# A change to a kernel

A Trainium2 kernel in Tile for eight cores. Each change is traced through the code before it is run; then its result is given, and at the end why.

## The inputs

From the reference program:

~~~python
kernel_name = 'mk_prb_d1_jaxref_r8_487780'
_drawn_inputs = setup_float32
def setup_float32(seed: int=0):
    np.random.seed(seed)
    _w = jnp.asarray
    def _L0_attn_setup():
        import jax, jax.numpy as jnp
        import numpy as np
        B, S, H = (2, 1024, 128)
        NUM_HEADS = 16
        HEAD_DIM = H // NUM_HEADS
        KERNEL = 7
        DILATION = 1
        SCALE = 1.0 / np.sqrt(HEAD_DIM)
        key = jax.random.key(0)
        ks = jax.random.split(key, 9)
        init = 0.02
        return {'hidden_states': jax.random.normal(ks[0], (B, S, H), dtype=jnp.float32), 'w_q': jax.random.normal(ks[1], (H, H), dtype=jnp.float32) * init, 'b_q': jnp.zeros((H,), dtype=jnp.float32), 'w_k': jax.random.normal(ks[2], (H, H), dtype=jnp.float32) * init, 'b_k': jnp.zeros((H,), dtype=jnp.float32), 'w_v': jax.random.normal(ks[3], (H, H), dtype=jnp.float32) * init, 'b_v': jnp.zeros((H,), dtype=jnp.float32), 'w_o': jax.random.normal(ks[4], (H, H), dtype=jnp.float32) * init, 'b_o': jnp.zeros((H,), dtype=jnp.float32)}
    _L0_attn_in = _L0_attn_setup()
    def _L0_ffn_setup():
        import jax, jax.numpy as jnp
        import numpy as np
        E = 8
        K = 2
        R = 64
        ALPHA = 128.0
        SCALING = ALPHA / R
        key = jax.random.key(0)
        k0, k1, k2, k3 = jax.random.split(key, 4)
        B, S, D = (4, 512, 128)
        x = jax.random.normal(k0, (B, S, D), jnp.float32)
        Wg = jax.random.normal(k1, (E, D), jnp.float32) * 0.02
        bg = jnp.zeros((E,), jnp.float32)
        W1 = jax.random.normal(k2, (E, R, D), jnp.float32) * (1.0 / np.sqrt(D))
        W2 = jax.random.normal(k3, (E, D, R), jnp.float32) * 0.02
        return {'x': x, 'Wg': Wg, 'bg': bg, 'W1': W1, 'W2': W2}
    _L0_ffn_in = _L0_ffn_setup()
    _d = {'L0_attn_hidden_states': _L0_attn_in['hidden_states'], 'L0_attn_w_q': _L0_attn_in['w_q'], 'L0_attn_b_q': _L0_attn_in['b_q'], 'L0_attn_w_k': _L0_attn_in['w_k'], 'L0_attn_b_k': _L0_attn_in['b_k'], 'L0_attn_w_v': _L0_attn_in['w_v'], 'L0_attn_b_v': _L0_attn_in['b_v'], 'L0_attn_w_o': _L0_attn_in['w_o'], 'L0_attn_b_o': _L0_attn_in['b_o'], 'L0_ffn_Wg': _L0_ffn_in['Wg'], 'L0_ffn_bg': _L0_ffn_in['bg'], 'L0_ffn_W1': _L0_ffn_in['W1'], 'L0_ffn_W2': _L0_ffn_in['W2']}
    _x0 = _d['L0_attn_hidden_states']
    _d['L0_attn_hidden_states'] = jax.random.normal(jax.random.fold_in(jax.random.key(0), 1), (16, 512, 128), dtype=_x0.dtype)
    del _x0
    return _d
def setup_float32(seed=0):
    import zlib
    import numpy as np
    out = dict(_drawn_inputs(seed))
    spreads = {'L0_attn_b_q': (0.0, 0.8),
     'L0_attn_b_k': (0.0, 0.8),
     'L0_attn_b_v': (0.0, 0.333),
     'L0_attn_b_o': (0.0, 0.1),
     'L0_ffn_bg': (0.0, 0.1)}
    factors = {'L0_attn_w_q': 8.0, 'L0_attn_w_k': 8.0, 'L0_attn_w_v': 2.969}
    for name, (base, spread) in spreads.items():
        noise = np.random.default_rng([zlib.crc32(name.encode()), seed]).standard_normal(out[name].shape)
        drawn = base * np.exp(spread * noise) if base else spread * noise
        out[name] = jnp.asarray(drawn.astype(out[name].dtype))
    for name, factor in factors.items():
        out[name] = (out[name] * factor).astype(out[name].dtype)
    return out
def setup_inputs():
    return {k: jnp.asarray(v).astype(jnp.bfloat16) for k, v in setup_float32(0).items()}
~~~

## The kernel

This version passes the check below.

~~~python
import ml_dtypes
import numpy as np
import concourse.bass as bass
from concourse import mybir
from concourse.libnrt import (
    PhysicalAddress,
    get_dma_mask_from_physical,
    logical_to_physical_core_id,
)
P = 128
J = 8
H = 16
D = 8
NO = 7
E = 8
NC = 4
BF = mybir.dt.bfloat16
F32 = mybir.dt.float32
ALU = mybir.AluOpType
ACT = mybir.ActivationFunctionType
AX = mybir.AxisListType
EPS = 1e-5
NEG = -1e30
SCALING = 2.0
def input_shard_spec():
    return {"L0_attn_hidden_states": (("core_a", "core_b", "hbm"), None, None)}
def _consts():
    c = np.zeros((P, 2 * P + 2 * 3 * 3 * H), np.float32)
    c[:, :P] = np.eye(P)
    for h in range(H):
        for d in range(D):
            c[h * D + d, P + d * H + h] = 1.0
    left = np.zeros((P, 3, 3, H), np.float32)
    right = np.zeros((P, 3, 3, H), np.float32)
    for j in range(3):
        for o in range(3):
            if j + o < 3:
                left[[0, 64], j, o] = NEG
            if j + o >= 2:
                right[[63, 127], j, o] = NEG
    c[:, 2 * P:2 * P + 144] = left.reshape(P, 144)
    c[:, 2 * P + 144:] = right.reshape(P, 144)
    return c.astype(ml_dtypes.bfloat16)
def _shifts(ap, n):
    dims = [list(d) for d in ap.ap]
    return bass.AP(ap.tensor, ap.offset, [dims[0], [P, n]] + dims[1:])
def kernel(tc, ins, outs):
    nc = tc.nc
    cst_d = nc.inline_tensor(_consts(), name="own_consts")
    with (
        tc.tile_pool(name="w", bufs=1) as wp,
        tc.tile_pool(name="wk", bufs=3) as wk,
        tc.tile_pool(name="dr", bufs=1, space=bass.MemoryType.DRAM) as dp,
        tc.tile_pool(name="ps", bufs=4, space=bass.MemoryType.PSUM) as pb,
        tc.tile_pool(name="psc", bufs=2, space=bass.MemoryType.PSUM) as psc,
        tc.tile_pool(name="pso", bufs=2, space=bass.MemoryType.PSUM) as pso,
    ):
        gth = [wp.tile([P, 8, 2 * P], BF, name=f"gth{k}") for k in range(4)]
        with tc.collective(replica_groups=[list(range(8))], shared_outs=[g[:] for g in gth], sems=4) as cc:
            with tc.manual_schedule():
                _body(tc, nc, ins, outs[0], cst_d, cc, gth, wp, wk, dp, pb, psc, pso)
def _body(tc, nc, ins, out_d, cst_d, cc, gth, wp, wk, dp, pb, psc, pso):
    V, S, G, T, SP = nc.vector, nc.scalar, nc.gpsimd, nc.tensor, nc.sync
    x_tok = ins["L0_attn_hidden_states"][:, :, :].flatten_outer_dims().rearrange("(p j) f -> p j f", j=J)
    out_tok = out_d[:, :, :].flatten_outer_dims().rearrange("(r p j) f -> r p j f", r=8, j=J)
    def tile(shape, dtype, name):
        return wp.tile(shape, dtype, name=name)
    xt = tile([P, J, P], BF, "xt")
    SP.dma_start(out=xt[:, 0:4], in_=x_tok[:, 0:4])
    SP.dma_start(out=xt[:, 4:8], in_=x_tok[:, 4:8])
    cst = tile([P, 2 * P + 288], BF, "cst")
    SP.dma_start(out=cst[:], in_=cst_d[:, :])
    ident = cst[:, 0:P]
    perm = cst[:, P:2 * P]
    mask_l = cst[:, 2 * P:2 * P + 144].rearrange("p (j o h) -> p j o h", j=3, o=3)
    mask_r = cst[:, 2 * P + 144:2 * P + 288].rearrange("p (j o h) -> p j o h", j=3, o=3)
    wraw = tile([P, 3, P], BF, "wraw")
    SP.dma_start(out=wraw[:, 0], in_=ins["L0_attn_w_k"][:, :])
    SP.dma_start(out=wraw[:, 1], in_=ins["L0_attn_w_q"][:, :])
    SP.dma_start(out=wraw[:, 2], in_=ins["L0_attn_w_v"][:, :])
    w1n = tile([P, NC, P], BF, "w1n")
    SP.dma_start(out=w1n[:], in_=ins["L0_ffn_W1"][:, :, :].flatten_outer_dims().rearrange("(p c) d -> p c d", c=NC))
    w2n = tile([P, E, 64], BF, "w2n")
    SP.dma_start(out=w2n[:], in_=ins["L0_ffn_W2"][:, :, :].rearrange("e d r -> d e r"))
    wo = tile([P, P], BF, "wo")
    SP.dma_start(out=wo[:], in_=ins["L0_attn_w_o"][:, :])
    bqb = tile([P, P], BF, "bqb")
    G.dma_start(out=bqb[:], in_=ins["L0_attn_b_q"][None, :].to_broadcast([P, P]))
    wg = tile([E, P], BF, "wg")
    G.dma_start(out=wg[:], in_=ins["L0_ffn_Wg"][:, :])
    bg = tile([1, E], BF, "bg")
    G.dma_start(out=bg[:], in_=ins["L0_ffn_bg"][None, :])
    bv = tile([P, 1], BF, "bv")
    G.dma_start(out=bv[:], in_=ins["L0_attn_b_v"][:, None])
    bo = tile([1, P], BF, "bo")
    G.dma_start(out=bo[:], in_=ins["L0_attn_b_o"][None, :])
    S.preload_act_table_set("natural_log_exp_and_others")
    heat = tile([P, 512], BF, "heat")
    V.memset(heat[:], 0.0)
    ones = tile([1, P], BF, "ones")
    V.memset(ones[:], 1.0)
    xnT = tile([P, J, 130], BF, "xnT")
    V.memset(xnT[:, 5:8, 0:1], 0.0)
    V.memset(xnT[:, 0:3, 129:130], 0.0)
    hot = pso.tile([P, 512], F32, name="hot", tag="po")
    def keep_warm(n):
        for _ in range(n):
            T.matmul(hot[:], lhsT=heat[:, 0:P], rhs=heat[:], start=True, stop=True)
    wall = tile([P, 3, D, H], BF, "wall")
    for t in range(3):
        G.tensor_copy(out=wall[:, t], in_=wraw[:, t].rearrange("p (h d) -> p d h", d=D))
    wk_, wq_, wv_ = (wall[:, t].rearrange("p d h -> p (d h)") for t in range(3))
    bqp_t = tile([P, D, H], BF, "bqp")
    G.tensor_copy(out=bqp_t[:], in_=bqb[:].rearrange("p (h d) -> p d h", d=D))
    bqp = bqp_t[:].rearrange("p d h -> p (d h)")
    st = tile([P, J, 6], F32, "st")
    rstd = tile([P, J], F32, "rstd")
    mean = tile([P, J], F32, "mean")
    nb = tile([P, J], F32, "nb")
    dif = tile([P, J], F32, "dif")
    var = tile([P, J], F32, "var")
    lnv = tile([P, J], F32, "lnv")
    xn = tile([P, J, P], BF, "xn")
    def half(k):
        return slice(4 * k, 4 * k + 4)
    def bn(j):
        V.bn_stats(out=st[:, j], in_=xt[:, j])
    def ln_a(k):
        s = half(k)
        V.tensor_tensor(out=dif[:, s], in0=st[:, s, 1], in1=st[:, s, 4], op=ALU.subtract)
        V.scalar_tensor_tensor(out=var[:, s], in0=st[:, s, 2], scalar=P * EPS, in1=st[:, s, 5],
                               op0=ALU.add, op1=ALU.add)
    def ln_b(k):
        s = half(k)
        V.scalar_tensor_tensor(out=lnv[:, s], in0=dif[:, s], scalar=32.0, in1=dif[:, s], op0=ALU.mult, op1=ALU.mult)
        V.scalar_tensor_tensor(out=mean[:, s], in0=dif[:, s], scalar=-0.5, in1=st[:, s, 1], op0=ALU.mult, op1=ALU.add)
    def ln_c(k):
        s = half(k)
        V.tensor_tensor(out=var[:, s], in0=var[:, s], in1=lnv[:, s], op=ALU.add)
        S.activation(out=lnv[:, s], in_=var[:, s], func=ACT.Ln, scale=1.0 / P)
        S.activation(out=rstd[:, s], in_=lnv[:, s], func=ACT.Exp, scale=-0.5)
    def apply(j):
        V.tensor_scalar(out=xn[:, j], in0=xt[:, j], scalar1=mean[:, j:j + 1], scalar2=rstd[:, j:j + 1],
                        op0=ALU.subtract, op1=ALU.mult)
    def sapply(j):
        V.scalar_tensor_tensor(out=nb[:, j:j + 1], in0=mean[:, j:j + 1], scalar=-1.0, in1=rstd[:, j:j + 1],
                               op0=ALU.mult, op1=ALU.mult)
        S.activation(out=xn[:, j], in_=xt[:, j], func=ACT.Identity, scale=rstd[:, j:j + 1], bias=nb[:, j:j + 1])
    def big(shape, dtype, name):
        return pb.tile(shape, dtype, name=name, tag="big")
    def xpose(k, js):
        pt = big([P, 4, P], BF, "ptx")
        for j in js:
            T.transpose(pt[:, j], xn[:, 4 * k + j], ident)
        S.copy(out=xnT[:, half(k), 1:129], in_=pt[:])
    wgt = tile([P, E], BF, "wgt")
    w1t = tile([P, NC, P], BF, "w1t")
    w2t = tile([P, NC, P], BF, "w2t")
    wop = tile([P, P], BF, "wop")
    crow = tile([1, P], BF, "crow")
    def weights_g():
        pt = psc.tile([P, E], BF, name="ptg", tag="sc")
        T.transpose(pt[:], wg[:], cst[0:E, 0:E])
        S.copy(out=wgt[:], in_=pt[:])
    def weights_1():
        pt = big([P, NC, P], BF, "pt1")
        for c in range(NC):
            T.transpose(pt[:, c], w1n[:, c], ident)
        S.copy(out=w1t[:], in_=pt[:])
    def weights_2():
        pt = big([P, NC, P], BF, "pt2")
        for c in range(NC):
            T.transpose(pt[:, c], w2n[:].rearrange("d e r -> d (e r)").rearrange("d (p c) -> d c p", c=NC)[:, c], ident)
        S.mul(w2t[:], pt[:], SCALING)
    def weights_o():
        pw = big([P, 2, P], F32, "pw")
        T.matmul(pw[:, 0], lhsT=perm, rhs=wo[:], start=True, stop=False, skip_group_check=True)
        T.matmul(pw[0:1, 1], lhsT=bv[:], rhs=wo[:], start=False, stop=False, skip_group_check=True)
        T.matmul(pw[0:1, 1], lhsT=ones[:, 0:1], rhs=bo[:], start=False, stop=True, skip_group_check=True)
        S.copy(out=wop[:], in_=pw[:, 0])
        S.copy(out=crow[:], in_=pw[0:1, 1])
    kk = tile([P, 14, P], BF, "kk")
    vv = tile([P, 14, P], BF, "vv")
    qq = tile([P, J, P], BF, "qq")
    def win(w):
        j = w - 3
        if j < 0:
            return xnT[:, j + 8, 0:128]
        if j > 7:
            return xnT[:, j - 8, 2:130]
        return xnT[:, j, 1:129]
    def vcopy(out, in_):
        V.tensor_copy(out=out, in_=in_)
    def scopy(out, in_):
        S.copy(out=out, in_=in_)
    def proj(dst, w, wins, ev):
        ps = big([P, 4, P], F32, "ps")
        n = len(wins)
        for i, x in enumerate(wins):
            T.matmul(ps[:, i], lhsT=win(x), rhs=w, start=True, stop=True)
        ev(out=dst[:, wins[0]:wins[0] + n], in_=ps[:, 0:n])
    def query_v(k):
        ps = big([P, 4, P], F32, "psq")
        for i in range(4):
            T.matmul(ps[:, i], lhsT=win(4 * k + i + 3), rhs=wq_, start=True, stop=True)
        V.tensor_tensor(out=qq[:, half(k)], in0=ps[:], in1=bqp.unsqueeze(1).to_broadcast([P, 4, P]), op=ALU.add)
    def query_s(k):
        ps = big([P, 4, P], F32, "psq")
        T.matmul(ps[:], lhsT=ones[:], rhs=bqp[0:1].unsqueeze(1).to_broadcast([1, 4, P]), start=True, stop=False,
                 skip_group_check=True)
        for i in range(4):
            T.matmul(ps[:, i], lhsT=win(4 * k + i + 3), rhs=wq_, start=False, stop=True, skip_group_check=True)
        S.copy(out=qq[:, half(k)], in_=ps[:])
    plg = pso.tile([P, J, E], F32, name="plg", tag="po")
    def logits(k):
        if k == 0:
            T.matmul(plg[:], lhsT=ones[:], rhs=bg[:].unsqueeze(1).to_broadcast([1, J, E]), start=True, stop=False,
                     skip_group_check=True)
        for j in range(4 * k, 4 * k + 4):
            T.matmul(plg[:, j], lhsT=win(j + 3), rhs=wgt[:], start=False, stop=True, skip_group_check=True)
    m8 = tile([P, J, E], F32, "m8")
    df = tile([P, J, 1], F32, "df")
    g1 = tile([P, J, 1], F32, "g1")
    ge1 = tile([P, J, E], F32, "ge1")
    ge2 = tile([P, J, E], F32, "ge2")
    gu = tile([P, J, E], F32, "gu")
    gate = tile([P, E, J], BF, "gate")
    m1, m2 = m8[:, :, 0:1], m8[:, :, 1:2]
    def bc(a):
        return a.to_broadcast([P, J, E])
    def top():
        for j in range(J):
            V.max(out=m8[:, j], in_=plg[:, j])
    def gates_a():
        V.tensor_tensor(out=df[:], in0=m2, in1=m1, op=ALU.subtract)
        V.tensor_tensor(out=ge1[:], in0=plg[:], in1=bc(m1), op=ALU.is_ge)
        V.tensor_tensor(out=ge2[:], in0=plg[:], in1=bc(m2), op=ALU.is_ge)
        S.activation(out=df[:], in_=df[:], func=ACT.Exp)
        S.activation(out=df[:], in_=df[:], func=ACT.Ln, bias=1.0)
        S.activation(out=g1[:], in_=df[:], func=ACT.Exp, scale=-1.0)
    def gates_b():
        V.scalar_tensor_tensor(out=gu[:], in0=ge1[:], scalar=2.0, in1=ge2[:], op0=ALU.mult, op1=ALU.subtract)
        V.tensor_tensor(out=ge2[:], in0=ge2[:], in1=ge1[:], op=ALU.subtract)
        V.tensor_tensor(out=gu[:], in0=gu[:], in1=bc(g1[:]), op=ALU.mult)
        V.tensor_tensor(out=gate[:].rearrange("p e j -> p j e"), in0=gu[:], in1=ge2[:], op=ALU.add)
    gt = tile([E * J, P], BF, "gt")
    gd = dp.tile([E, J * P], BF, name="gd")
    gx = tile([P, J, P], BF, "gx")
    def spread():
        pgt = big([E * J, P], BF, "pgt")
        T.transpose(pgt[:], gate[:].rearrange("p e j -> p (e j)"), ident)
        S.copy(out=gt[:], in_=pgt[:])
        SP.dma_start(out=gd[:].rearrange("e (j p) -> (e j) p", j=J), in_=gt[:])
        SP.dma_start(out=gx[:].rearrange("p j t -> p (j t)"),
                     in_=gd[:].unsqueeze(1).to_broadcast([E, 16, J * P]))
    scs = [psc.tile([P, 4, NO, H], F32, name=f"sc{k}", tag="sc") for k in range(2)]
    pps = [None, None]
    pns = [None, None]
    rss = [None, None]
    sums = [None, None]
    def scores_v(j, n):
        pr = wk.tile([P, 2, NO, P], BF, name="pr")
        V.tensor_tensor(out=pr[:, 0:n], in0=_shifts(kk[:, j:j + NO], n),
                        in1=qq[:, j:j + n].unsqueeze(2).to_broadcast([P, n, NO, P]), op=ALU.mult)
        return j, n, pr
    def scores_p(job):
        j, n, pr = job
        k, i = j // 4, j % 4
        for d in range(D):
            T.matmul(scs[k][:, i:i + n], lhsT=ident, rhs=pr[:, 0:n, :, d * H:(d + 1) * H],
                     start=(d == 0 and i == 0), stop=(d == D - 1), skip_group_check=True)
    def edges(k):
        if k == 0:
            T.matmul(scs[0][:, 0:3, 0:3], lhsT=ident, rhs=mask_l, start=False, stop=True, skip_group_check=True)
        else:
            T.matmul(scs[1][:, 1:4, 4:7], lhsT=ident, rhs=mask_r, start=False, stop=True, skip_group_check=True)
    def peak(k):
        nmx = wk.tile([P, 4, H], BF, name="nmx")
        V.tensor_reduce(out=nmx[:], in_=scs[k][:].rearrange("p j o h -> p j h o"), axis=AX.X, op=ALU.max, negate=True)
        T.matmul(scs[k][:], lhsT=ident, rhs=nmx[:].unsqueeze(2).to_broadcast([P, 4, NO, H]),
                 start=False, stop=True, skip_group_check=True)
    def expo(k):
        pps[k] = tile([P, 4, NO, H], BF, f"pp{k}")
        S.activation(out=pps[k][:], in_=scs[k][:], func=ACT.Exp, scale=float(1 / np.sqrt(D)))
    def sumup(k):
        sums[k] = big([P, 4, H], F32, "sm")
        for o in range(NO):
            T.matmul(sums[k][:], lhsT=ident, rhs=pps[k][:, :, o], start=(o == 0), stop=(o == NO - 1))
    def inverse(k):
        lns = tile([P, 4, H], F32, f"lns{k}")
        rss[k] = tile([P, 4, H], BF, f"rs{k}")
        S.activation(out=lns[:], in_=sums[k][:], func=ACT.Ln)
        S.activation(out=rss[k][:], in_=lns[:], func=ACT.Exp, scale=-1.0)
    def inverse_v(k):
        rss[k] = tile([P, 4, H], BF, f"rs{k}")
        with nc.allow_low_precision("softmax weights are bf16"):
            V.reciprocal(out=rss[k][:], in_=sums[k][:])
    def normalise(k):
        pns[k] = tile([P, 4, NO, H], BF, f"pn{k}")
        V.tensor_tensor(out=pns[k][:], in0=pps[k][:], in1=rss[k][:].unsqueeze(2).to_broadcast([P, 4, NO, H]),
                        op=ALU.mult)
    ots = [None] * 4
    def weigh(j):
        r, i = j // 2, j % 2
        pv = wk.tile([P, NO, D, H], BF, name="pv")
        V.tensor_tensor(out=pv[:], in0=vv[:, j:j + NO].rearrange("p o (d h) -> p o d h", d=D),
                        in1=pns[j // 4][:, j % 4].unsqueeze(2).to_broadcast([P, NO, D, H]), op=ALU.mult)
        if i == 0:
            ots[r] = big([P, 2, P], F32, "ot")
        for o in range(NO):
            T.matmul(ots[r][:, i], lhsT=pv[:, o], rhs=ident, start=(o == 0), stop=(o == NO - 1))
    hc = tile([P, 4, NC, 2, P], BF, "hc")
    hg = tile([P, 4, NC, 2, P], BF, "hg")
    yb = tile([P, J, P], BF, "yb")
    pos = [None, None]
    def hidden(r, u):
        ps = psc.tile([P, 2, 2, P], F32, name="psh", tag="sc")
        for i in range(2):
            T.matmul(ps[:, i], lhsT=w1t[:, 2 * u + i], rhs=xnT[:, 2 * r:2 * r + 2, 1:129], start=True, stop=True)
        S.activation(out=hc[:, r, 2 * u:2 * u + 2], in_=ps[:], func=ACT.Gelu)
    def gating(r):
        V.tensor_tensor(out=hg[:, r], in0=hc[:, r], in1=gx[:, 2 * r:2 * r + 2].unsqueeze(1).to_broadcast([P, NC, 2, P]),
                        op=ALU.mult)
    def outputs(k):
        po = pso.tile([P, 4, P], F32, name="po", tag="po")
        pos[k] = po
        T.matmul(po[:], lhsT=ident, rhs=xt[:, half(k)], start=True, stop=False, skip_group_check=True)
        T.matmul(po[:], lhsT=ones[:], rhs=crow[:].unsqueeze(1).to_broadcast([1, 4, P]),
                 start=False, stop=False, skip_group_check=True)
    def ffn2(r):
        for i in range(2):
            for c in range(NC):
                T.matmul(pos[r // 2][:, (2 * r + i) % 4], lhsT=hg[:, r, c, i], rhs=w2t[:, c], start=False, stop=False,
                         skip_group_check=True)
    def out_a(r, ev):
        ob = wk.tile([P, 2, P], BF, name="ob")
        ev(out=ob[:], in_=ots[r][:])
        return ob
    def out_b(r, ob):
        for i in range(2):
            T.matmul(pos[r // 2][:, (2 * r + i) % 4], lhsT=ob[:, i], rhs=wop[:], start=False, stop=True,
                     skip_group_check=True)
    def out_c(r, ev):
        i = (2 * r) % 4
        ev(out=yb[:, 2 * r:2 * r + 2], in_=pos[r // 2][:, i:i + 2])
    def gather(r):
        a, b = 2 * r, 2 * r + 2
        SP.dma_start(out=out_tok[0, :, a:b], in_=yb[:, a:b])
        for arm in tc.SwitchCoreId([mybir.EngineType.Pool, mybir.EngineType.SP], n=128):
            rank = arm.logical % 8
            root = arm.logical - rank
            core = lambda i: PhysicalAddress.from_phys(
                logical_to_physical_core_id(root + i, arm.node_id_4), node_id=arm.node_id_4)
            dst = core(0)
            if rank:
                cc.remote_dma(
                    gth[r][:, rank], yb[:, a:b].rearrange("p j f -> p (j f)"),
                    remote_sem=cc.sems[r], pid=dst.pnc, routing_id=dst.rid,
                    dma_engine_mask=get_dma_mask_from_physical(arm.pa.phys, dst.phys))
            else:
                total = sum(get_dma_mask_from_physical(core(i).phys, dst.phys).bit_count() for i in range(1, 8))
                cc.wait_entry_barrier(synchronizes=[gth[r][:]])
                cc.wait_inc(cc.sems[r], total, acquire=[gth[r][:]])
                SP.dma_start(out=out_tok[1:8, :, a:b].rearrange("r p j f -> p r (j f)"), in_=gth[r][:, 1:8])
    keep_warm(10)
    for j in range(5):
        bn(j)
    ln_a(0)
    bn(5)
    ln_b(0)
    bn(6)
    ln_c(0)
    bn(7)
    ln_a(1)
    ln_b(1)
    apply(0)
    ln_c(1)
    apply(1)
    apply(2)
    apply(3)
    weights_g()
    xpose(0, (0, 1, 2, 3))
    keep_warm(2)
    for j in (4, 5, 6, 7):
        apply(j)
    xpose(1, (0, 1, 2, 3))
    proj(kk, wk_, (3, 4, 5, 6), vcopy)
    query_v(0)
    keep_warm(1)
    proj(kk, wk_, (0, 1, 2), scopy)
    proj(kk, wk_, (7, 8, 9, 10), scopy)
    j0 = scores_v(0, 1)
    logits(0)
    logits(1)
    query_s(1)
    j1 = scores_v(1, 2)
    scores_p(j0)
    proj(kk, wk_, (11, 12, 13), scopy)
    j3 = scores_v(3, 1)
    scores_p(j1)
    proj(vv, wv_, (0, 1, 2, 3), scopy)
    top()
    scores_p(j3)
    edges(0)
    gates_a()
    proj(vv, wv_, (4, 5, 6, 7), scopy)
    peak(0)
    expo(0)
    j4 = scores_v(4, 2)
    proj(vv, wv_, (8, 9, 10, 11), scopy)
    gates_b()
    scores_p(j4)
    sumup(0)
    spread()
    j6 = scores_v(6, 2)
    inverse(0)
    scores_p(j6)
    edges(1)
    weights_1()
    proj(vv, wv_, (12, 13), scopy)
    normalise(0)
    weigh(0)
    weights_2()
    peak(1)
    weights_o()
    expo(1)
    S.preload_act_table_set("gelu_and_others")
    weigh(1)
    sumup(1)
    outputs(0)
    hidden(0, 0)
    hidden(0, 1)
    weigh(2)
    inverse_v(1)
    ob0 = out_a(0, scopy)
    weigh(3)
    hidden(1, 0)
    normalise(1)
    out_b(0, ob0)
    weigh(4)
    hidden(1, 1)
    gating(0)
    ffn2(0)
    weigh(5)
    hidden(2, 0)
    out_c(0, scopy)
    gather(0)
    outputs(1)
    ob2 = out_a(1, scopy)
    out_b(1, ob2)
    gating(1)
    ffn2(1)
    hidden(2, 1)
    weigh(6)
    out_c(1, scopy)
    gather(1)
    weigh(7)
    hidden(3, 0)
    gating(2)
    ob4 = out_a(2, scopy)
    out_b(2, ob4)
    ffn2(2)
    hidden(3, 1)
    ob6 = out_a(3, vcopy)
    out_b(3, ob6)
    out_c(2, scopy)
    gather(2)
    gating(3)
    ffn2(3)
    out_c(3, scopy)
    gather(3)
~~~

## The check

Each version is built for the chip and then run in the instruction-level simulator with its race detector on. The run must end, and the outputs must be finite and agree with the reference within bounds. A version can fail by a data race, a semaphore race, a deadlock, NaN or inf, wrong values, a read of memory that it has not written, or a refusal by the build. The simulator fills memory that was never written with NaN and refuses most reads of bytes that still belong to an earlier tile. Tile gives a tile its slot at its first write; tiles of one tag take their slots in the order in which the code first writes them, while other ready work may be reordered; a deadlock over slots is found when the kernel is built.

## Change 1, to the kernel above

~~~diff
--- before.py
+++ after.py
@@ -50,7 +50,6 @@
     with (
         tc.tile_pool(name="w", bufs=1) as wp,
         tc.tile_pool(name="wk", bufs=3) as wk,
-        tc.tile_pool(name="dr", bufs=1, space=bass.MemoryType.DRAM) as dp,
         tc.tile_pool(name="ps", bufs=4, space=bass.MemoryType.PSUM) as pb,
         tc.tile_pool(name="psc", bufs=2, space=bass.MemoryType.PSUM) as psc,
         tc.tile_pool(name="pso", bufs=2, space=bass.MemoryType.PSUM) as pso,
@@ -58,8 +57,8 @@
         gth = [wp.tile([P, 8, 2 * P], BF, name=f"gth{k}") for k in range(4)]
         with tc.collective(replica_groups=[list(range(8))], shared_outs=[g[:] for g in gth], sems=4) as cc:
             with tc.manual_schedule():
-                _body(tc, nc, ins, outs[0], cst_d, cc, gth, wp, wk, dp, pb, psc, pso)
-def _body(tc, nc, ins, out_d, cst_d, cc, gth, wp, wk, dp, pb, psc, pso):
+                _body(tc, nc, ins, outs[0], cst_d, cc, gth, wp, wk, pb, psc, pso)
+def _body(tc, nc, ins, out_d, cst_d, cc, gth, wp, wk, pb, psc, pso):
     V, S, G, T, SP = nc.vector, nc.scalar, nc.gpsimd, nc.tensor, nc.sync
     x_tok = ins["L0_attn_hidden_states"][:, :, :].flatten_outer_dims().rearrange("(p j) f -> p j f", j=J)
     out_tok = out_d[:, :, :].flatten_outer_dims().rearrange("(r p j) f -> r p j f", r=8, j=J)
@@ -224,17 +223,18 @@
     ge1 = tile([P, J, E], F32, "ge1")
     ge2 = tile([P, J, E], F32, "ge2")
     gu = tile([P, J, E], F32, "gu")
-    gate = tile([P, E, J], BF, "gate")
+    gate = tile([P, J, E], BF, "gate")
     m1, m2 = m8[:, :, 0:1], m8[:, :, 1:2]
     def bc(a):
         return a.to_broadcast([P, J, E])
     def top():
         for j in range(J):
             V.max(out=m8[:, j], in_=plg[:, j])
-    def gates_a():
+    def gates_a0():
         V.tensor_tensor(out=df[:], in0=m2, in1=m1, op=ALU.subtract)
         V.tensor_tensor(out=ge1[:], in0=plg[:], in1=bc(m1), op=ALU.is_ge)
         V.tensor_tensor(out=ge2[:], in0=plg[:], in1=bc(m2), op=ALU.is_ge)
+    def gates_a1():
         S.activation(out=df[:], in_=df[:], func=ACT.Exp)
         S.activation(out=df[:], in_=df[:], func=ACT.Ln, bias=1.0)
         S.activation(out=g1[:], in_=df[:], func=ACT.Exp, scale=-1.0)
@@ -242,17 +242,16 @@
         V.scalar_tensor_tensor(out=gu[:], in0=ge1[:], scalar=2.0, in1=ge2[:], op0=ALU.mult, op1=ALU.subtract)
         V.tensor_tensor(out=ge2[:], in0=ge2[:], in1=ge1[:], op=ALU.subtract)
         V.tensor_tensor(out=gu[:], in0=gu[:], in1=bc(g1[:]), op=ALU.mult)
-        V.tensor_tensor(out=gate[:].rearrange("p e j -> p j e"), in0=gu[:], in1=ge2[:], op=ALU.add)
-    gt = tile([E * J, P], BF, "gt")
-    gd = dp.tile([E, J * P], BF, name="gd")
+        V.tensor_tensor(out=gate[:], in0=gu[:], in1=ge2[:], op=ALU.add)
     gx = tile([P, J, P], BF, "gx")
-    def spread():
-        pgt = big([E * J, P], BF, "pgt")
-        T.transpose(pgt[:], gate[:].rearrange("p e j -> p (e j)"), ident)
-        S.copy(out=gt[:], in_=pgt[:])
-        SP.dma_start(out=gd[:].rearrange("e (j p) -> (e j) p", j=J), in_=gt[:])
-        SP.dma_start(out=gx[:].rearrange("p j t -> p (j t)"),
-                     in_=gd[:].unsqueeze(1).to_broadcast([E, 16, J * P]))
+    def spread_p(k):
+        pg = big([P, 4, P], F32, "pg")
+        for i in range(4):
+            T.matmul(pg[:, i], lhsT=gate[:, 4 * k + i].unsqueeze(2).to_broadcast([P, E, 16]), rhs=ident,
+                     start=True, stop=True)
+        return pg
+    def spread_c(k, pg, ev):
+        ev(out=gx[:, half(k)], in_=pg[:])
     scs = [psc.tile([P, 4, NO, H], F32, name=f"sc{k}", tag="sc") for k in range(2)]
     pps = [None, None]
     pns = [None, None]
@@ -379,93 +378,95 @@
     apply(2)
     apply(3)
     weights_g()
+    weights_1()
     xpose(0, (0, 1, 2, 3))
-    keep_warm(2)
     for j in (4, 5, 6, 7):
         apply(j)
     xpose(1, (0, 1, 2, 3))
     proj(kk, wk_, (3, 4, 5, 6), vcopy)
     query_v(0)
-    keep_warm(1)
+    weights_2()
     proj(kk, wk_, (0, 1, 2), scopy)
     proj(kk, wk_, (7, 8, 9, 10), scopy)
     j0 = scores_v(0, 1)
     logits(0)
     logits(1)
     query_s(1)
+    proj(kk, wk_, (11, 12, 13), scopy)
     j1 = scores_v(1, 2)
     scores_p(j0)
-    proj(kk, wk_, (11, 12, 13), scopy)
+    weights_o()
     j3 = scores_v(3, 1)
     scores_p(j1)
     proj(vv, wv_, (0, 1, 2, 3), scopy)
-    top()
     scores_p(j3)
     edges(0)
-    gates_a()
+    j4 = scores_v(4, 2)
     proj(vv, wv_, (4, 5, 6, 7), scopy)
+    j6 = scores_v(6, 2)
+    scores_p(j4)
+    proj(vv, wv_, (8, 9, 10, 11), scopy)
     peak(0)
+    top()
+    gates_a0()
     expo(0)
-    j4 = scores_v(4, 2)
-    proj(vv, wv_, (8, 9, 10, 11), scopy)
-    gates_b()
-    scores_p(j4)
-    sumup(0)
-    spread()
-    j6 = scores_v(6, 2)
-    inverse(0)
     scores_p(j6)
     edges(1)
-    weights_1()
+    gates_a1()
+    peak(1)
     proj(vv, wv_, (12, 13), scopy)
-    normalise(0)
-    weigh(0)
-    weights_2()
-    peak(1)
-    weights_o()
+    sumup(0)
+    inverse(0)
+    gates_b()
     expo(1)
     S.preload_act_table_set("gelu_and_others")
+    normalise(0)
+    pg0 = spread_p(0)
+    spread_c(0, pg0, scopy)
+    sumup(1)
+    hidden(0, 0)
+    weigh(0)
+    outputs(0)
+    hidden(0, 1)
     weigh(1)
-    sumup(1)
-    outputs(0)
-    hidden(0, 0)
-    hidden(0, 1)
+    hidden(1, 0)
+    pg1 = spread_p(1)
     weigh(2)
-    inverse_v(1)
     ob0 = out_a(0, scopy)
     weigh(3)
-    hidden(1, 0)
-    normalise(1)
+    hidden(1, 1)
     out_b(0, ob0)
-    weigh(4)
-    hidden(1, 1)
     gating(0)
     ffn2(0)
-    weigh(5)
-    hidden(2, 0)
+    inverse_v(1)
+    normalise(1)
     out_c(0, scopy)
     gather(0)
+    spread_c(1, pg1, scopy)
+    hidden(2, 0)
+    weigh(4)
     outputs(1)
     ob2 = out_a(1, scopy)
+    hidden(2, 1)
     out_b(1, ob2)
     gating(1)
+    weigh(5)
     ffn2(1)
-    hidden(2, 1)
-    weigh(6)
+    hidden(3, 0)
     out_c(1, scopy)
     gather(1)
-    weigh(7)
-    hidden(3, 0)
+    weigh(6)
+    hidden(3, 1)
     gating(2)
     ob4 = out_a(2, scopy)
     out_b(2, ob4)
     ffn2(2)
-    hidden(3, 1)
-    ob6 = out_a(3, vcopy)
-    out_b(3, ob6)
+    weigh(7)
     out_c(2, scopy)
     gather(2)
+    ob6 = out_a(3, scopy)
     gating(3)
+    out_b(3, ob6)
     ffn2(3)
-    out_c(3, scopy)
+    out_c(3, vcopy)
     gather(3)
~~~

### Trace

1. The diff, hunk by hunk.
- Pool "dr" (DRAM) and the `dp` parameter go.
- `gate` changes from [P,E,J] to [P,J,E]. `gates_a` splits into `gates_a0` (Vector) and `gates_a1` (Scalar). `gt`, `gd` and the old `spread` go. `spread_p` takes a "big" PSUM tile `pg` and runs four matmuls; `spread_c` copies it to half of `gx`.
- The driver drops two `keep_warm` calls and moves `weights_1/2/o`, `top`, the gates, `peak(1)`, `expo(1)`, `hidden`, `weigh`, `inverse_v(1)`, `normalise(1)` and the evacuations. `ob6` now goes by Scalar and the last `out_c` by Vector. Tags touched: big (4 slots), sc (2), po (2), pr, pv, ob, nmx (3 each).

2. Does anything still name removed objects? `dp` served only `gd`, and both are gone; the call and signature agree: `wp, wk, pb, psc, pso`. `gt` has no reader left. The names `gates_a0`, `gates_a1`, `spread_p` and `spread_c` are defined before the driver runs.

3. Are the values of `gx` the same? Before, `gx[e*16+r, j, t] = gate[t, e, j]` through DRAM. Now `lhsT=gate[:, 4 * k + i].unsqueeze(2).to_broadcast([P, E, 16])` has column m = e*16+r holding gate[p, j, e]. The product with `ident` is out[m, t] = gate[t, j, m//16]. For k=0, i=0 this is j=0; for k=1, i=3 it is j=7. `half(k)` puts it at 4k..4k+3. W1 is loaded as `"(p c) d"` with c=4, so row p belongs to expert 4p//64 = p//16, which agrees. A one-hot product of bf16 values summed in fp32 is exact, so the bf16 copy returns the same number.

4. Is the new operand legal? The stationary side is [128, 8, 16], 128 columns with an inner step of 0, bf16 in SBUF; its partitions come from dim 0. `weigh` already gives a three-dimensional stationary operand `pv[:, o]`, [128, 8, 16]. Zero-step patterns appear as moving operands in `outputs` and `peak`, not as stationary ones. The Trainium skill's TensorE page lets fast weight load take column steps from -1,023 to 1,024, a range that includes 0. The output is 128 fp32 columns, and `pg` is 4*128*4 = 2048 bytes, one bank. Four `start=True` matmuls write disjoint columns and none accumulates later, so cleared bits do no harm. This operand is the newest access; no printed line forbids it.

5. Tag "big", in order of first write: 1 pt1, 2 ptx0, 3 ptx1, 4 kk3-6, 5 psq0, 6 pt2, 7 kk0-2, 8 kk7-10, 9 psq1, 10 kk11-13, 11 pw, 12 vv0-3, 13 vv4-7, 14 vv8-11, 15 vv12-13, 16 sm0, 17 pg0, 18 sm1, 19 ot0, 20 pg1, 21 ot1, 22 ot2, 23 ot3. Tiles 1 to 15 are evacuated within the function that writes them. sm0 ends at `inverse(0)` and pg0 at `spread_c(0, pg0, scopy)`. Can the long-lived ones jam? At `weigh(2)` sm1, ot0, pg1 and ot1 are live: exactly four, ot1 taking a free slot. ot2 comes at `weigh(4)`, after `out_a(0)`, `inverse_v(1)` and `spread_c(1, pg1, scopy)` have ended ot0, sm1 and pg1. ot3 at `weigh(6)` follows `out_a(1)`. No tile waits on a release that the program places after it.

6. Tag "sc": ptg, sc0, sc1, then eight psh. sc1 is first written by `scores_p(j4)`, after ptg's copy. `hidden(0, 0)` and `hidden(0, 1)` follow both `expo(0)` and `expo(1)`, so sc0 and sc1 are ended. Each later psh is read by its own Gelu at once. Tag "po": hot ends after `keep_warm(10)`, plg after `gates_a0`; `outputs(0)` and `outputs(1)` come later, and po1 needs only plg's slot while po0 still lives.

7. Tag pr: five tiles. j4's pr needs j0's, whose `scores_p(j0)` comes earlier; j6's needs j1's, read by `scores_p(j1)` before. With j4 and j6 both issued before `scores_p(j4)`, two are live. pv and ob stay within three.

8. Scores: is a chain damaged? For scs[0], j0 has start at d=0, i=0; j1 and j3 add without start and overwrite clear bits. `edges(0)` precedes `peak(0)`. For scs[1], j4 starts, j6 follows, then `edges(1)`, `peak(1)`, `expo(1)`. kk reads: j4 with n=2 reaches window 11 and j6 window 13, both after `proj(kk, wk_, (11, 12, 13), scopy)`, and qq 4..7 come from `query_s(1)`. All written first.

9. Gates: `top` follows both `logits`. `gates_a0` writes df, ge1, ge2; `gates_a1` makes g1; `gates_b` reads them and writes `gate`; `spread_p(0)` comes after. Could an Exp or Ln run with the Gelu set? `gates_a1`, `inverse(0)` and `expo(1)` all precede `S.preload_act_table_set("gelu_and_others")`; afterwards the reciprocal is `inverse_v(1)` on Vector, and Scalar has Gelu and copies only.

10. Weights moved early: `weights_1` needs w1n, `weights_2` w2n, `weights_o` wo, bv, bo and perm, all with DMAs at the top. `crow` precedes `outputs(0)`; `w1t` precedes `hidden`; `w2t` and `wop` precede their first use. pw's opening matmul clears all four quadrants before the two unstarted ones write row 0.

11. Tail. `weigh(0..3)` follow `normalise(0)`; `weigh(4)` follows `normalise(1)`. `gating(0)` and `gating(1)` use gx 0..3, from `spread_c(0`; `gating(2)` and `gating(3)` use 4..7, from `spread_c(1`, earlier. hc for r is filled by both hidden calls before `gating(r)`. `out_a(1)` follows `weigh(3)`, `out_a(2)` follows `weigh(5)`, `out_a(3)` follows `weigh(7)`. Each `out_c(r)` comes after `out_b(r)` and `ffn2(r)`. po0 keeps one opening start before any addition, and po1 likewise.

12. Do the removed DMAs carry ordering for the gathers? They were two SP transfers through gd; their consumer edges now run from Tensor and Scalar to `gx`, tiles that Tile tracks. Each `gather(r)` keeps its semaphore `cc.sems[r]`, its buffer `gth[r]` and the order 0 to 3, with yb slices written just before. Vector's `out_c` at the end reads fp32 PSUM, which it may do, and yb is tracked. PSUM pairs on one bank, such as `out_c(0)` beside later adds, are serialised by Tile's bank tracking.

13. SBUF shrinks by gt's 256 bytes per partition; nothing large is added.

14. Weighed: no slot cycle, no read before a write, no changed arithmetic. The riskiest access is the zero-step stationary operand in `spread_p`, whose index algebra closes through `"(p c) d"` and whose shape matches `weigh`'s. The forecast is a pass.

Verdict before the run: it passes the check (chance of passing: 88 in 100).

### Result

The version was refused by the build.

~~~text
AssertionError: matmul: the stationary operand (lhsT) lowers to [[64, 128], [1, 8], [0, 16]], which must be a [K, M] pattern with exactly one free dimension (got 3 dims including the partition dim); slice or rearrange lhsT so its free dims merge (the compiler back end: "RHS AP can only have one free dimension")
~~~

## Trying a fix

The message's pattern [[64, 128], [1, 8], [0, 16]] is the stationary operand of `spread_p`: 64 = J*E is the row of `gate`, [1, 8] walks the experts and [0, 16] repeats each. A step of 1 over 8 and a step of 0 over 16 cannot merge, so two free dimensions remain where one is allowed. The change set this off with `lhsT=gate[:, 4 * k + i].unsqueeze(2).to_broadcast([P, E, 16])`. The comparison with `pv[:, o]` in step 4 fails, because that slice is contiguous and merges to 128 elements. A repair must hold the sixteen copies in memory. The last Vector instruction of `gates_b` can write them, since a Vector input may be broadcast; a slice for one j is then 128 adjacent elements. The other stationary operands are single slices or merge.

~~~diff
--- before.py
+++ after.py
@@ -224,5 +224,5 @@
     ge2 = tile([P, J, E], F32, "ge2")
     gu = tile([P, J, E], F32, "gu")
-    gate = tile([P, J, E], BF, "gate")
+    gate = tile([P, J, E, 16], BF, "gate")
     m1, m2 = m8[:, :, 0:1], m8[:, :, 1:2]
     def bc(a):
@@ -243,10 +243,11 @@
         V.tensor_tensor(out=ge2[:], in0=ge2[:], in1=ge1[:], op=ALU.subtract)
         V.tensor_tensor(out=gu[:], in0=gu[:], in1=bc(g1[:]), op=ALU.mult)
-        V.tensor_tensor(out=gate[:], in0=gu[:], in1=ge2[:], op=ALU.add)
+        V.tensor_tensor(out=gate[:], in0=gu[:].unsqueeze(3).to_broadcast([P, J, E, 16]),
+                        in1=ge2[:].unsqueeze(3).to_broadcast([P, J, E, 16]), op=ALU.add)
     gx = tile([P, J, P], BF, "gx")
     def spread_p(k):
         pg = big([P, 4, P], F32, "pg")
         for i in range(4):
-            T.matmul(pg[:, i], lhsT=gate[:, 4 * k + i].unsqueeze(2).to_broadcast([P, E, 16]), rhs=ident,
+            T.matmul(pg[:, i], lhsT=gate[:, 4 * k + i].rearrange("p e r -> p (e r)"), rhs=ident,
                      start=True, stop=True)
         return pg
~~~

Each stationary operand becomes [P, 128] with a step of 1, so one free dimension remains, and column e*16+r still holds the gate of expert e. `gate` grows from 128 to 2048 bytes per partition, small beside the usable SBUF. The broadcast inputs have at most three free dimensions, as in `normalise`. The remaining risk is a second fault in the reordered driver that the refusal hid; the recount of the slots of "big", "sc" and "po" finds none. Chance of passing: 88 in 100.

The patched version passed the check.

The run confirms that this operand was what the build refused and that the reordered driver behind it passes; the patched version was not run on a chip. The patch cures the fault for the check and keeps the change whole. It gives up the small `gate`: the last instruction of `gates_b` now writes 1024 elements per partition, not 64. A Vector copy of `gate` into a second, wider tile before `spread_p(0)` should also do, though it was not run. The try's "must hold the sixteen copies in memory" is too strict: a constant 0/1 stationary matrix that picks row m//16 out of the transposed gates would need no copies of the gates as its source.

## Why change 1 failed

Outside `perf_mode=DoubleRow`, a stationary operand is a [K, M] pattern and may have one free dimension once its dimensions are merged. The rule comes from the message, which quotes the compiler back end.

Before the change the gates met TensorE only in `T.transpose(pgt[:], gate[:].rearrange("p e j -> p (e j)"), ident)`, whose free dimensions merge. The sixteen copies were made by the DMA that read `gd[:].unsqueeze(1).to_broadcast([E, 16, J * P])`, where no stationary operand is involved.

On a chip. The build refuses this version, so no program exists and nothing reaches a chip.

The trace in hindsight. The forecast of a pass was wrong, and step 4 is where it went wrong. It looked at the right operand and took `weigh`'s `pv[:, o]` as a precedent by its shape. It named the new operand's inner step of 0 but wrote out the [step, count] pairs of neither operand, and so did not see that only `pv[:, o]` merges to one free dimension.

The step also leaned on the column-step range for fast weight load, a condition for a fast way of loading weights, given for a single column step; it says nothing of two free dimensions. It had itself noted that zero-step patterns stand as moving operands in `outputs` and `peak`, not as stationary ones, then closed on "no printed line forbids it".

The forecast in step 14 rests on the same likeness of shape and fails with it. The patched version keeps the rest of the reordered driver and passes, so nothing else in the change stood in the way of the check.

To carry over. When a change gives a matmul a new stationary operand, write its [step, count] pairs and merge them: outside `perf_mode=DoubleRow`, more than one free dimension left, as a zero-step repeat of each of several elements leaves, is refused by the build, even where a contiguous operand of the same shape passes.
